# A change to a kernel

A Trainium2 kernel in raw Bass for eight cores. Each change is traced through the code before it is run; then its result is given, and at the end why.

## The inputs

From the reference program:

~~~python
kernel_name = 'mk_prb_d2_jaxref_1024_1e7640'
~~~

The reference program's inputs, by name, type and shape, before any split over the cores:

~~~text
L0_attn_x: float32 [8, 2048, 1024]
L0_attn_W_in: float32 [2048, 1024]
L0_attn_W_state: float32 [128, 1024]
L0_attn_W_dt: float32 [128, 1024]
L0_attn_b_dt: float32 [128]
L0_attn_A_log: float32 [128]
L0_attn_W_C: float32 [1024, 128]
L0_attn_D: float32 [1024]
L0_attn_W_out: float32 [1024, 1024]
L0_ffn_gate_w: float32 [8, 1024]
L0_ffn_w_gate: float32 [4096, 1024]
L0_ffn_w_up: float32 [4096, 1024]
L0_ffn_w_down: float32 [1024, 4096]
L0_ffn_A1: float32 [8, 16, 1024]
L0_ffn_B1: float32 [8, 4096, 16]
L0_ffn_A3: float32 [8, 16, 1024]
L0_ffn_B3: float32 [8, 4096, 16]
L0_ffn_A2: float32 [8, 16, 4096]
L0_ffn_B2: float32 [8, 1024, 16]
L1_attn_log_lambda: float32 [1024]
L1_attn_b_w: float32 [1024, 1024]
L1_attn_b_b: float32 [1024]
L1_attn_c_w: float32 [1024, 1024]
L1_attn_c_b: float32 [1024]
L1_ffn_gate_w: float32 [16, 1024]
L1_ffn_w1: float32 [16, 1024, 512]
L1_ffn_w2: float32 [16, 512, 1024]
L1_ffn_w3: float32 [16, 1024, 512]
L1_ffn_ws1: float32 [1024, 1024]
L1_ffn_ws2: float32 [1024, 1024]
L1_ffn_ws3: float32 [1024, 1024]
~~~

## The kernel

This version passes the check below. Parts that the changes do not touch are left out, as marked.

~~~python
import numpy as np
from contextlib import ExitStack
import concourse.bass as bass
import concourse.mybir as mybir
# ... lines 5 to 10 stand in the diff
AX = mybir.AxisListType
T = 2048
D = 1024
NT = T // 128
NTB = 4
NDC = 8
NFC = 32
E0, E1, R = 8, 16, 16
# ... lines 19 to 24 stand in the diff
    def __init__(self, handle, at):
        self.handle, self.at, self.total = handle, at, 0
    def inc(self, key, by=1):
        self.total += by
        self.at[key] = self.total
        return self.handle, by
    def val(self, key):
        return self.handle, self.at.get(key, 1)
# ... lines 33 to 35 left out
def _prep_weights(ins):
# ... lines 37 to 51 left out
    for k, nm in enumerate(("L0_ffn_w_gate", "L0_ffn_w_up")):
        wg = ins[nm].reshape(32, 128, 8, 128)
        st[:, :, k * 1024:(k + 1) * 1024] = wg.transpose(0, 3, 2, 1).reshape(32, 128, 1024)
    for k, nm in enumerate(("L0_ffn_B1", "L0_ffn_B3")):
# ... lines 56 to 77 left out
    v[:, 26] = 1e-5
# ... lines 79 to 89 stand in the diff
    return {k: np.ascontiguousarray(a, dtype=f) for k, a in w.items()}
_W_SHAPES = {
    "wun": [128, 8192], "wga": [128, 8192], "wsd": [128, 2048], "wc": [128, 1024],
    "wot": [128, 8192], "a13": [128, 2048], "gw0": [128, 64], "gw1": [128, 128],
# ... lines 94 to 100 stand in the diff
    values = {}
    _program(values)
    return _program(values)
def _program(values):
    nc = bass.Bass("TRN2", target_bir_lowering=False)
    x = nc.dram_tensor("x", [T, D], F32, kind="ExternalInput").ap()
    W = {nm: nc.dram_tensor(nm, sh, F32, kind="ExternalInput").ap()
         for nm, sh in _W_SHAPES.items()}
    out = nc.dram_tensor("out", [T, D], F32, kind="ExternalOutput").ap()
# ... lines 110 to 117 stand in the diff
    w0_sp = nc.dram_tensor("w0_sp", [128, 1024], F32, kind="Internal").ap()
    with ExitStack() as ctx:
        def sem(nm):
            return Count(ctx.enter_context(nc.semaphore(nm)), values.setdefault(nm, {}))
        top = 16512
        O_XNT = top
        O_WD = O_XNT + 32 * KB
        O_R = O_WD + 64 * KB
        O_STR = O_R + 64 * KB
# ... lines 127 to 129 left out
        O_RING = O_W0 + 4 * KB
        O_B2 = O_RING + 7 * KB
        O_XST1 = O_B2 + 2 * KB
        O_XNB1 = O_XST1 + 4 * KB
        O_SMALL = O_XNB1 + 2 * KB
        def at(nm, off, shape, dt=BF16):
            return nc.alloc_sbuf_tensor_at(nm, shape, dt, offset=off)
# ... lines 137 to 181 left out
        MM = [MALL[:, 1024 * k:1024 * k + 1024] for k in range(2)]
# ... lines 183 to 188 left out
        XST = [at("XST0", O_RING, [128, D], F32), at("XST1", O_XST1, [128, D], F32)]
        XNB = [at("XNB0", O_RING + 4 * KB, [128, D]), at("XNB1", O_XNB1, [128, D])]
# ... lines 191 to 208 stand in the diff
        PR = at("PR1", OG + 3 * KB, [128, 4, NT, 16], F32)
        PROD = at("PROD1", OG + 7 * KB, [128, 4, NT, 16], F32)
# ... lines 211 to 213 left out
        OG2 = OG + 11 * KB + 512
# ... lines 215 to 220 left out
        RK = at("RK1", OG2 + 1152, [128, 4, NT], F32)
        STK = at("STK1", OG2 + 1408, [128, 4, NT], F32)
# ... lines 223 to 248 stand in the diff
        VC = {"bdt": 0, "alog": 1, "dcol": 2, "ll": 10, "bb": 18, "eps": 26, "negrate": 27,
              "lam": 28, "oml": 36, "omlbb": 44, "t0": 52, "t1": 53, "rank16": 56, "rank8": 64,
              "rank4": 68}
        def vc(nm, w=1, j=0):
# ... lines 253 to 255 left out
        con_v = sem("constants_by_vector")
# ... lines 257 to 263 stand in the diff
        rs_ready = sem("rstd_step")
# ... lines 265 to 303 left out
        ac_ready = sem("act_ready")
        zm_v = sem("z_mixed")
        xp_in = [sem(f"x1p_tile_in{i}") for i in range(2)]
        dn_full = sem("down_in_psum")
# ... lines 308 to 312 left out
        xt1_full = sem("xn1_transposed_in_psum")
# ... lines 314 to 321 stand in the diff
        h_ready = sem("h_scanned")
        log1_full = sem("logits1_in_psum")
        log1_kept = sem("logits1_kept")
        g1_v = sem("gating1_step_by_vector")
# ... lines 326 to 333 stand in the diff
        ss_ready = sem("shared_silu_ready")
        sa_ready = sem("shared_act_ready")
        ew_in = [sem(f"expert_weights_in{i}") for i in range(NS)]
        xr_in = [sem(f"block_rows_in{i}") for i in range(2)]
        rt_full = sem("block_rows_transposed_in_psum")
        rt_ready = sem("block_rows_transposed")
        e1_full = sem("expert_h1_in_psum")
        e3_full = sem("expert_h3_in_psum")
        es_ready = sem("expert_silu_ready")
        ea_ready = sem("expert_rows_act_ready")
        at_full = sem("expert_act_transposed_in_psum")
# ... lines 345 to 353 stand in the diff
        def U(h, fc, tb2):
            return (h * NFC + fc) * 2 + tb2
        NU = 2 * NFC
        def sync_program(sync):
            sync.dma_start(out=vcon[:, :], in_=W["vcon"]).then_inc(*con_in.inc("vcon", 16))
            sync.dma_start(out=ident[:, :], in_=W["ident"]).then_inc(*con_in.inc("ident", 16))
# ... lines 360 to 368 left out
            for i in range(NT):
# ... lines 370 to 372 left out
                if i + 4 < NT:
                    sync.wait_ge(*xp_out[i % 4].val(i))
                    sync.dma_start(out=XS[i % 4][:, :], in_=x[(i + 4) * 128:(i + 5) * 128, :]
# ... lines 376 to 388 stand in the diff
                    sync.dma_start(out=XST[t % 2][:, :], in_=x1p[i * 128:(i + 1) * 128, :]
                                   ).then_inc(*xp_in[t % 2].inc(i, 16))
                if h == 1:
                    sync.wait_ge(*x1_out[1].val(7))
                    sync.wait_ge(*xn1_ready.val(7))
                    sync.wait_ge(*xn_out[1].val(7))
                load_x1p(1)
                sync.wait_ge(*ac_ready.val(U(h, NFC - 1, 1)))
                sync.wait_ge(*zz_full.val((U(h, NFC - 1, 1), 1)))
                sync.wait_ge(*zm_v.val((h, 1, 5)))
                load_x1p(0)
                if h == 0:
# ... lines 401 to 408 stand in the diff
                    sync.dma_start(out=x1d[i * 128:(i + 1) * 128, :], in_=XST[t % 2][:, :]
                                   ).then_inc(*x1_out[t % 2].inc(i, 16))
                    sync.wait_ge(*xn1_ready.val(i))
                    sync.dma_start(out=xnd[i * 128:(i + 1) * 128, :], in_=XNB[t % 2][:, :]
                                   ).then_inc(*xn_out[t % 2].inc(i, 16))
                    if t + 2 < 8:
                        sync.wait_ge(*x1_out[t % 2].val(i))
                        load_x1p(t + 2)
                if h == 0:
# ... lines 418 to 457 stand in the diff
                               ).then_inc(*p_out[i % 2].inc(i, 16))
                sync.wait_ge(*p_out[i % 2].val(i))
# ... lines 460 to 470 stand in the diff
                               in_=W["wd"][:, fc * 1024:(fc + 2) * 1024]).then_inc(*wd_in.inc(0, 16))
        def cast_expert(pool, n):
            e, (nm, off) = n // 3, (("w1", 0), ("w3", 4096), ("w2", 8192))[n % 3]
            pool.dma_start(out=wcat[e * 128:(e + 1) * 128, off:off + 4096], in_=W[nm][e]
                           ).then_inc(*wcat_out.inc(0, 16))
        def load_expert(pool, s, j):
            b = s * SL + j
            pool.indirect_dma_start(out=EW[s][:, :], out_offset=None, in_=wcat,
# ... lines 479 to 488 stand in the diff
# ... lines 489 to 491 left out
            pool.dma_start(out=WC[:, :], in_=W["wc"]).then_inc(*w_in["wc"].inc(0, 16))
# ... lines 493 to 511 left out
            for h in range(2):
                for fc in range(NFC):
                    n = h * NFC + fc
                    if n >= 3:
                        p = n - 3
                        pool.wait_ge(*zz_full.val((U(p // NFC, p % NFC, 1), 1)))
# ... lines 518 to 521 left out
                        if h == 0 and fc == 7:
                            for i in range(4):
# ... lines 524 to 572 stand in the diff
# ... lines 573 to 659 left out
            for n, (ec, tb) in enumerate(XB_ORDER):
                act.wait_ge(*xb_full.val(n))
# ... lines 662 to 666 left out
# ... lines 667 to 692 stand in the diff
                    act.activation(ES[p % 2][:, :], PS[1 + p % 2][:, :], AF.Silu).then_inc(*es_ready.inc(p))
# ... lines 694 to 705 stand in the diff
            if n >= 3:
                act.wait_ge(*a_ready.val(n - 3))
            if n == 4 * NFC:
                act.wait_ge(*x1_out[0].val(6))
                act.wait_ge(*xn_out[0].val(6))
            act.activation(SR[n % 3][:, :], PS[i % 2][:, :], AF.Silu).then_inc(*s_ready.inc(n))
        def ln1_scalar(act, i):
# ... lines 713 to 720 left out
# ... lines 721 to 728 stand in the diff
        def tensor_program(pe):
# ... lines 730 to 741 left out
            def fold():
                pe.wait_ge(*w_in["wsd"].val(0))
                pe.wait_ge(*w_in["wun"].val(0))
                for k in range(4):
                    for q in range(2):
                        dc = 2 * k + q
# ... lines 748 to 999 left out
        def layer1(pe):
# ... lines 1001 to 1009 left out
# ... lines 1010 to 1029 stand in the diff
                    m = pe.matmul(PS[ic % 2][:, :], lhsT=WS1[:, dc, ic * 128:(ic + 1) * 128],
                                  rhs=XNT[:, dc, tb * 512:(tb + 1) * 512], start=dc == 0, stop=dc == 7)
                m.then_inc(*s1_full.inc((tb, ic)))
# ... lines 1033 to 1039 stand in the diff
            def rows_transposed(p):
                pe.wait_ge(*xr_in[p % 2].val(p))
# ... lines 1042 to 1048 stand in the diff
                m.then_inc(*rt_full.inc(p))
            def first(p, lo, bank, full):
                w = EW[p % NS]
                for dc in range(8):
                    m = pe.matmul(PS[bank][:, :], lhsT=XRT[p % 2][:, dc, :],
# ... lines 1054 to 1062 stand in the diff
                        pe.wait_ge(*es_ready.val(p - 2))
                    first(p, 0, 1 + p % 2, e1_full)
                if p > 0:
                    pe.wait_ge(*ea_ready.val(p - 1))
                    if p >= 2:
                        pe.wait_ge(*at_ready.val(p - 2))
                    for ic in range(4):
# ... lines 1070 to 1103 stand in the diff
            vec.wait_ge(*con_in.val("ident"))
# ... lines 1105 to 1108 left out
            vec.tensor_tensor(vc("t1"), vc("t1"), vc("t0"), OP.add).then_inc(*con_v.inc("softplus"))
# ... lines 1110 to 1303 left out
        def down_vector(vec, h):
# ... lines 1305 to 1321 left out
            for t in range(8):
# ... lines 1323 to 1325 left out
                for dh in range(2):
                    n = 2 * i + dh
                    cols = slice(dh * 512, dh * 512 + 512)
# ... lines 1329 to 1349 left out
        def layer1_vector(vec):
            vec.wait_ge(*log1_full.val(15))
            vec.tensor_copy(SC[:, 0:8, :], LG1[:, :, :]).then_inc(*log1_kept.inc("h0"))
# ... lines 1353 to 1386 stand in the diff
                                   OP.mult, OP.add).then_inc(*h_ready.inc(ec))
        def top4(vec):
            def step(nm, instr):
                instr.then_inc(*g1_v.inc(nm))
                vec.wait_ge(*g1_v.val(nm))
# ... lines 1392 to 1423 left out
                step(("X", k), vec.scalar_tensor_tensor(CU[:, :, :], PR[:, k, :, :], -4.0, CU[:, :, :],
                                                        OP.mult, OP.add))
            step("sel", vec.tensor_scalar(SELB[:, :, :], CU[:, :, :], 0.0, None, OP.is_lt))
        def places(vec):
            def step(nm, instr):
                instr.then_inc(*g1_v.inc(nm))
# ... lines 1430 to 1436 stand in the diff
                                           first_rows.unsqueeze(1).broadcast_to([128, 16, 16]), OP.is_gt))
            step("blocks", vec.tensor_reduce(NBK[:, :], NBT[:, :, :], AX.X, OP.add))
            step("ends", vec.tensor_tensor_scan(END[:, :], one.broadcast_to([128, 16]), NBK[:, :], 0.0,
                                                OP.mult, OP.add))
            step("starts", vec.tensor_tensor(STA[:, :], END[:, :], NBK[:, :], OP.subtract))
            ranks = PS[5][:, 0:256].rearrange("p (t e) -> p t e", t=NT, e=16)
            step("rk0", vec.tensor_tensor(PROD[:, :, :, :], PR[:, :, :, :], of_slot(ranks), OP.mult))
            step("rk1", vec.tensor_reduce(RK[:, :, :], PROD[:, :, :, :], AX.X, OP.add))
            step("st0", vec.tensor_tensor(PROD[:, :, :, :], PR[:, :, :, :],
                                          STA[:, :].unsqueeze(1).unsqueeze(1).broadcast_to([128, 4, NT, 16]),
# ... lines 1447 to 1452 stand in the diff
            same = NEQ[:, :, :].rearrange("p s j -> p (s j)")
            step("eb0", vec.tensor_tensor(EBT[:, :, :], END[:, :].unsqueeze(1).broadcast_to([128, NB, 16]),
                                          block.unsqueeze(2).broadcast_to([128, NB, 16]), OP.is_le))
            step("eb", vec.tensor_reduce(flat, EBT[:, :, :], AX.X, OP.add))
            step("first", vec.memset(NEQ[:, :, 0:1], 0.0))
            step("same", vec.tensor_tensor(NEQ[:, :, 1:SL], EB[:, :, 1:SL], EB[:, :, 0:SL - 1], OP.is_equal))
            step("row", vec.tensor_scalar(flat, flat, 128.0, part, OP.mult, OP.add))
            step("wix", vec.scalar_tensor_tensor(WIX[:, :], same, float(NOT_IN), flat, OP.mult, OP.add))
        def shared_vector(vec, tb):
            if tb == 0:
                vec.wait_ge(*xb_full.val(31))
                vec.wait_ge(*h_ready.val(7))
            for ic in range(8):
# ... lines 1466 to 1472 stand in the diff
            x_ = XT[i % 2]
            for dh in range(2):
# ... lines 1475 to 1489 stand in the diff
            block.sync(sync_program)
            block.scalar(scalar_program)
# ... lines 1492 to 1507 left out
~~~

## The check

Each version is built for the chip and then run in the instruction-level simulator with its race detector on. The run must end, and the outputs must be finite and agree with the reference within bounds. A version can fail by a data race, a semaphore race, a deadlock, NaN or inf, wrong values, a read of memory that it has not written, or a refusal by the build. The simulator fills memory that was never written with NaN and refuses most reads of bytes that still belong to an earlier tile.

## Change 1, to the kernel above

~~~diff
--- before.py
+++ after.py
@@ -5,6 +5,7 @@
 from concourse.bass_utils import run_bass_kernel_spmd
 F32 = mybir.dt.float32
 BF16 = mybir.dt.bfloat16
+F16 = mybir.dt.float16
 U32 = mybir.dt.uint32
 AF = mybir.ActivationFunctionType
 OP = mybir.AluOpType
@@ -19,6 +20,7 @@
 KB = 1024
 NS, SL = 4, 20
 NB = NS * SL
+NP = NB - 1
 NOT_IN = 8192
 DT_TOP = float(np.log(np.expm1(10.0)))
 class Count:
@@ -79,11 +81,12 @@
     v[:, 56:72] = np.arange(16, 0, -1)
     w["vcon"] = v
     w["ident"] = np.eye(128, dtype=f)
-    g = np.zeros((128, 128), f)
+    g = np.zeros((128, 192), f)
     g[:, 0:16] = 128 * np.arange(16)
-    g[:, 16:96] = np.arange(80)
-    g[:, 96] = np.arange(128)
-    g[:, 97] = 1
+    g[:, 16] = np.arange(128)
+    g[:, 17] = 1
+    g[:, 32:48] = 128 * np.arange(16)[None, :] + np.arange(128)[:, None]
+    g[:, 64:192] = np.arange(128)
     w["gcon"] = g
     w["tri"] = np.triu(np.ones((128, 128), f), 1)
     w["ones"] = np.ones((128, 128), f)
@@ -94,7 +97,7 @@
     "st": [32, 128, 2432], "wd": [128, 32768], "b2": [128, 1024],
     "bw": [128, 8192], "cw": [128, 8192], "ws1": [128, 8192], "ws3": [128, 8192],
     "ws2": [128, 8192], "w1": [16, 128, 4096], "w3": [16, 128, 4096],
-    "w2": [16, 128, 4096], "cb": [1, 1024], "gcon": [128, 128], "tri": [128, 128],
+    "w2": [16, 128, 4096], "cb": [1, 1024], "gcon": [128, 192], "tri": [128, 128],
     "ones": [128, 128], "vcon": [128, 80], "ident": [128, 128],
 }
 def build():
@@ -110,8 +113,7 @@
     x1p = nc.dram_tensor("x1p", [T, D], F32, kind="Internal").ap()
     x1d = nc.dram_tensor("x1d", [T, D], F32, kind="Internal").ap()
     xnd = nc.dram_tensor("xnd", [T, D], BF16, kind="Internal").ap()
-    xsd = nc.dram_tensor("xsd", [NB * 128, D], BF16, kind="Internal").ap()
-    ysd = nc.dram_tensor("ysd", [NB * 128, D], F32, kind="Internal").ap()
+    ysd = nc.dram_tensor("ysd", [NP * 128, D], F32, kind="Internal").ap()
     wcat = nc.dram_tensor("wcat", [E1 * 128, 12288], BF16, kind="Internal").ap()
     xa_sp = nc.dram_tensor("xa_sp", [128, 4096], BF16, kind="Internal").ap()
     m_sp = nc.dram_tensor("m_sp", [128, 2048], BF16, kind="Internal").ap()
@@ -191,18 +193,14 @@
         BW = at("BW", O_STR, [128, 8, 1024])
         V = [at(f"V{i}", O_R + 8 * KB * i, [128, T], F32) for i in range(4)]
         H1 = at("H1", O_R + 32 * KB, [128, 8, T])
-        WS1 = at("WS1", O_WD, [128, 8, 1024])
-        WS3 = at("WS3", O_WD + 16 * KB, [128, 8, 1024])
-        XN1 = at("XN1", O_WD + 32 * KB, [128, NT, D])
-        SHA = [at(f"SHA{i}", (O_STR + 8 * KB * i) if i < 2 else (O_R + 8 * KB * i), [128, 8, 512])
-               for i in range(4)]
-        SS = [at(f"SS{i}", O_RING + KB * i, [128, 512]) for i in range(3)]
+        WS1 = at("WS1", O_STR + 22 * KB, [128, 8, 1024])
+        WS3 = at("WS3", O_WD + 48 * KB, [128, 8, 1024])
+        SHA = [at(f"SHA{i}", o, [128, 8, 512]) for i, o in enumerate(
+            (O_STR, O_XNT + 48 * KB, O_XNT + 72 * KB, O_XNT + 96 * KB))]
         LG1 = at("LG1", O_SMALL + 1472, [128, 8, 16], F32)
-        ZERO = at("ZERO", O_XNB1, [128, D])
-        GC = at("GC", O_RING + 6 * KB, [128, 128], F32)
-        TRI = at("TRI", O_RING + 6 * KB + 512, [128, 128])
-        ONE = at("ONE", O_RING + 6 * KB + 768, [128, 128])
-        OG = O_STR + 16 * KB
+        R1 = at("R1", O_WD, [128, 4, NT, 128], F16)
+        B1 = at("B1", O_WD + 16 * KB, [128, 4, NT, NB], F16)
+        OG = O_WD + 26 * KB
         SC = at("SC1", OG, [128, NT, 16], F32)
         CU = at("CU1", OG + KB, [128, NT, 16], F32)
         E1Q = at("EQ1", OG + 2 * KB, [128, NT, 16], F32)
@@ -223,26 +221,36 @@
         NBK = at("NBK1", OG2 + 1664, [128, 16], F32)
         END = at("END1", OG2 + 1728, [128, 16], F32)
         STA = at("STA1", OG2 + 1792, [128, 16], F32)
+        QQ = at("QQ1", OG2 + 1856, [128, 4, NT], F32)
+        RR = at("RR1", OG2 + 2112, [128, 4, NT], F32)
+        BL = at("BL1", OG2 + 2368, [128, 4, NT], F32)
         EB = at("EB1", OG2, [128, NS, SL], F32)
         NEQ = at("NEQ1", OG2 + 320, [128, NS, SL], F32)
+        OC = O_WD + 41 * KB
+        GC = at("GC", OC, [128, 192], F32)
+        TRI = at("TRI", OC + KB, [128, 128])
+        ONE = at("ONE", OC + KB + 256, [128, 128])
+        SS = [at(f"SS{i}", OC + (2 + i) * KB, [128, 512]) for i in range(3)]
         CK = at("CK1", O_SMALL + 1472, [128, 4, NT], F32)
         POS = at("POS1", O_SMALL + 1728, [128, 4, NT], U32)
         WIX = at("WIX1", O_SMALL + 2272, [128, NB], U32)
-        OS = (O_WD + 32 * KB, O_WD + 56 * KB, O_XNT + 40 * KB, O_XNT)
-        EW = [at(f"EW{i}", o, [128, 12288]) for i, o in enumerate(OS)]
-        OB = O_STR + 16 * KB
+        IDX = at("IDX1", O_XNB1 + 1280, [128, NB], U32)
+        EW = [at(f"EW{i}", O_WD + 24 * KB * i, [128, 12288]) for i in range(NS)]
+        OB = O_STR + 8 * KB
         XR = [at(f"XR{i}", OB + 2 * KB * i, [128, D]) for i in range(2)]
         XRT = [at(f"XRT{i}", OB + (4 + 2 * i) * KB, [128, 8, 128]) for i in range(2)]
         ES = [at(f"ES{i}", OB + (8 + i) * KB, [128, 512]) for i in range(2)]
         EA = [at(f"EA{i}", OB + (10 + i) * KB, [128, 512]) for i in range(2)]
         EAT = [at(f"EAT{i}", OB + (12 + i) * KB, [128, 4, 128]) for i in range(2)]
-        YB = [at(f"YB{i}", OB + (14 + 4 * i) * KB, [128, D], F32) for i in range(2)]
-        CB = at("CB", OB + 22 * KB, [128, D], F32)
-        CW = at("CW", O_XNT + 24 * KB, [128, 8, 1024])
-        WS2 = at("WS2", O_WD + 32 * KB, [128, 8, 1024])
-        XT = [at(f"XT{i}", O_WD + (48 + 4 * i) * KB, [128, D], F32) for i in range(2)]
-        YG = [at(f"YG{i}", (O_WD + (56 + 4 * i) * KB) if i < 6 else (O_XNT + (40 + 4 * (i - 6)) * KB),
-                 [128, D], F32) for i in range(12)]
+        YB = [at(f"YB{i}", O_STR + (38 + 2 * i) * KB, [128, 512], F32) for i in range(3)]
+        WS3B = at("WS3B", O_WD, [128, 8, 1024])
+        CW = at("CW", O_WD + 24 * KB, [128, 8, 1024])
+        WS2 = at("WS2", O_WD + 48 * KB, [128, 8, 1024])
+        NYG = 7
+        YG = [at(f"YG{i}", (O_WD + (72 + 4 * i) * KB) if i < 6 else OB, [128, D], F32) for i in range(NYG)]
+        XT = [at(f"XT{i}", OB + (4 + 4 * i) * KB, [128, D], F32) for i in range(2)]
+        CB = at("CB", O_STR + 38 * KB, [128, D], F32)
+        S2R = [at(f"SP{i}", O_STR + (42 + i) * KB, [128, 512]) for i in range(3)]
         PS = [ctx.enter_context(nc.psum_tensor(f"PS{i}", [128, 512], F32)) for i in range(8)]
         def pb(i):
             return PS[i][:, :].bitcast(BF16)
@@ -257,7 +265,7 @@
         idb_ready = sem("identity_cast")
         w_in = {nm: sem("in_" + nm) for nm in
                 ("gw0", "gw1", "wun", "wsd", "wga", "wc", "wot", "a13", "b2", "bw", "cw",
-                 "ws1", "ws3", "ws2", "tri", "ones")}
+                 "ws1", "ws3", "ws3b", "ws2", "tri", "ones")}
         wd_in = sem("in_wd")
         xs_in = [sem(f"x_tile_in{i}") for i in range(8)]
         x_stats = sem("x_stats")
@@ -314,8 +322,6 @@
         xnt1_ready = sem("xnt1_ready")
         x1_out = [sem(f"x1_stored{i}") for i in range(2)]
         xn_out = [sem(f"xn1_stored{i}") for i in range(2)]
-        zero_ready = sem("zeros_ready")
-        zeros_out = sem("rows_zeroed")
         wcat_out = sem("expert_weights_cast")
         xb_full = sem("xb_in_psum")
         v_ready = sem("v_ready")
@@ -326,8 +332,8 @@
         g1_s = sem("gating1_step_by_scalar")
         gcon_in = sem("routing_constants_in")
         rank_full = sem("ranks_in_psum")
-        xn1_in = sem("xn1_rows_in")
-        rows_out = sem("rows_scattered")
+        b1_ready = sem("blocks_one_hot")
+        inv_full = sem("tokens_of_rows_in_psum")
         cb_in = sem("c_b_in")
         s1_full = sem("shared_h1_in_psum")
         s3_full = sem("shared_h3_in_psum")
@@ -345,9 +351,9 @@
         at_ready = sem("expert_act_transposed")
         ey_full = sem("expert_out_in_psum")
         ey_ready = sem("expert_out_kept")
-        y_out = [sem(f"expert_out_stored{i}") for i in range(2)]
+        y_out = [sem(f"expert_out_stored{i}") for i in range(3)]
         xt_in = [sem(f"x1_tile_in{i}") for i in range(2)]
-        yg_in = [sem(f"expert_rows_in{i}") for i in range(12)]
+        yg_in = [sem(f"expert_rows_in{i}") for i in range(NYG)]
         p_full = sem("layer1_out_in_psum")
         p_v = sem("layer1_out_step")
         p_out = [sem(f"out_stored{i}") for i in range(2)]
@@ -376,13 +382,6 @@
                                    ).then_inc(*xs_in[i % 4].inc(("again", i + 4), 16))
             for i in range(4):
                 sync.wait_ge(*xp_out[i].val(12 + i))
-            sync.wait_ge(*zero_ready.val(0))
-            flat = xsd.rearrange("(p r) d -> p (r d)", p=128)
-            for c in range(10):
-                sync.dma_start(out=flat[:, c * 8192:(c + 1) * 8192].rearrange("p (r d) -> p r d", r=8, d=D),
-                               in_=ZERO[:, :].unsqueeze(1).broadcast_to([128, 8, D])
-                               ).then_inc(*zeros_out.inc(0, 16))
-            sync.wait_ge(*zeros_out.val(0))
             for h in range(2):
                 def load_x1p(t):
                     i = 8 * h + t
@@ -401,8 +400,6 @@
                     sync.wait_ge(*spill.val(("xa",)))
                     sync.dma_start(out=XAALL[:, :], in_=xa_sp).then_inc(*xa_in.inc(0, 16))
                     sync.dma_start(out=W0B[:, :], in_=w0_sp).then_inc(*w0_in.inc(0, 16))
-                else:
-                    sync.dma_start(out=GC[:, :], in_=W["gcon"]).then_inc(*gcon_in.inc(0, 16))
                 for t in range(8):
                     i = 8 * h + t
                     sync.wait_ge(*x1_ready.val(2 * i + 1))
@@ -418,40 +415,25 @@
                     sync.wait_ge(*dn_full.val(15))
                     sync.dma_start(out=MALL[:, :], in_=m_sp).then_inc(*m_in.inc(0, 16))
             sync.wait_ge(*dn_full.val(31))
-            sync.wait_ge(*xn_out[0].val(14))
-            sync.wait_ge(*xn_out[1].val(15))
-            for i in range(NT):
-                sync.dma_start(out=XN1[:, i, :], in_=xnd[i * 128:(i + 1) * 128, :]
-                               ).then_inc(*xn1_in.inc(0, 16))
-            sync.wait_ge(*rows_out.val(0))
-            sync.wait_ge(*g1_v.val("c"))
-            sync.wait_ge(*g1_v.val("wix"))
-            sync.wait_ge(*x1_out[0].val(14))
-            sync.wait_ge(*x1_out[1].val(15))
-            sync.wait_ge(*sa_ready.val(31))
-            sync.dma_start(out=CB[:, :], in_=W["cb"].broadcast_to([128, D])).then_inc(*cb_in.inc(0, 16))
-            def load_rows(p):
+            sync.dma_start(out=GC[:, :], in_=W["gcon"]).then_inc(*gcon_in.inc(0, 16))
+            for i in range(2):
+                sync.wait_ge(*x1_out[i].val(14 + i))
+                sync.wait_ge(*xn_out[i].val(14 + i))
+            for p in range(NP):
                 b = (p % NS) * SL + p // NS
-                sync.dma_start(out=XR[p % 2][:, :], in_=xsd[b * 128:(b + 1) * 128, :]
-                               ).then_inc(*xr_in[p % 2].inc(p, 16))
-            def store_rows(p):
-                b = (p % NS) * SL + p // NS
-                sync.wait_ge(*ey_ready.val((p, 1)))
-                sync.dma_start(out=ysd[b * 128:(b + 1) * 128, :], in_=YB[p % 2][:, :]
-                               ).then_inc(*y_out[p % 2].inc(p, 16))
-            load_rows(0)
-            load_rows(1)
-            for p in range(NB):
-                if p + 2 < NB:
-                    sync.wait_ge(*rt_full.val(p))
-                    load_rows(p + 2)
-                if p > 0:
-                    store_rows(p - 1)
-            store_rows(NB - 1)
-            sync.wait_ge(*ey_full.val((NB - 4, 1)))
+                for dh in range(2):
+                    n = 2 * p + dh
+                    sync.wait_ge(*ey_ready.val(n))
+                    sync.dma_start(out=ysd[b * 128:(b + 1) * 128, dh * 512:(dh + 1) * 512], in_=YB[n % 3][:, :]
+                                   ).then_inc(*y_out[n % 3].inc(n, 16))
+            sync.wait_ge(*ea_ready.val(NP - 1))
+            sync.wait_ge(*at_ready.val(NP - 1))
             for i in range(2):
                 sync.dma_start(out=XT[i][:, :], in_=x1d[i * 128:(i + 1) * 128, :]
                                ).then_inc(*xt_in[i].inc(i, 16))
+            for n in range(2 * NP - 3, 2 * NP):
+                sync.wait_ge(*y_out[n % 3].val(n))
+            sync.dma_start(out=CB[:, :], in_=W["cb"].broadcast_to([128, D])).then_inc(*cb_in.inc(0, 16))
             for i in range(NT):
                 sync.wait_ge(*p_v.val((i, "y3")))
                 sync.dma_start(out=out[i * 128:(i + 1) * 128, :], in_=XT[i % 2][:, :]
@@ -460,11 +442,11 @@
                 if i + 2 < NT:
                     sync.dma_start(out=XT[i % 2][:, :], in_=x1d[(i + 2) * 128:(i + 3) * 128, :]
                                    ).then_inc(*xt_in[i % 2].inc(i + 2, 16))
-        def load_w(pool, nm, dst, n, by):
+        def load_w(pool, nm, dst, n, by, signal=None):
             flat = dst[:, :, :].rearrange("p a b -> p (a b)")
             for c in range(0, n, by):
                 pool.dma_start(out=flat[:, c:c + by], in_=W[nm][:, c:c + by]
-                               ).then_inc(*w_in[nm].inc(0, 16))
+                               ).then_inc(*w_in[signal or nm].inc(0, 16))
         def load_wd(pool, lo, hi):
             for fc in range(lo, hi, 2):
                 pool.dma_start(out=WD[:, fc:fc + 2, :].rearrange("p a b -> p (a b)"),
@@ -479,10 +461,10 @@
                                     in_offset=bass.IndirectOffsetOnAxis(ap=WIX[:, b:b + 1], axis=0),
                                     bounds_check=last_row[0], oob_is_err=False
                                     ).then_inc(*ew_in[s].inc(j, 16))
+        CAST_AT = list(range(14, NFC, 3)) + list(range(NFC + 4, 2 * NFC, 3))
         last_row = []
         def gpsimd_program(pool):
             last_row.append(pool.to_reg(E1 * 128 - 1))
-            pool.memset(ZERO[:, :], 0.0).then_inc(*zero_ready.inc(0))
             pool.wait_ge(*xs_in[3].val(3))
             load_w(pool, "wsd", WSD, 2048, 2048)
             load_w(pool, "wun", WUN, 8192, 2048)
@@ -524,49 +506,76 @@
                                 pool.wait_ge(*xp_out[i].val(12 + i))
                         if h == 0 and 7 <= fc < 11:
                             load_wd(pool, 24 + 2 * (fc - 7), 26 + 2 * (fc - 7))
-                        if 12 <= n < 60:
-                            cast_expert(pool, n - 12)
+                        if n in CAST_AT:
+                            cast_expert(pool, CAST_AT.index(n))
+                        if n == NFC + 2:
+                            for t in range(8):
+                                pool.wait_ge(*dn_full.val(2 * t + 1))
+                                cast_expert(pool, len(CAST_AT) + 2 * t)
+                                cast_expert(pool, len(CAST_AT) + 2 * t + 1)
             pool.wait_ge(*zz_full.val((U(1, NFC - 1, 1), 1)))
             load_w(pool, "bw", BW, 8192, 2048)
-            pool.wait_ge(*ac_ready.val(U(1, NFC - 1, 1)))
+            done = len(CAST_AT) + 16
+            for n in range(done, 48):
+                pool.wait_ge(*dn_full.val(17 + 2 * ((n - done) // 2)))
+                cast_expert(pool, n)
+            pool.wait_ge(*dn_full.val(31))
             pool.dma_start(out=TRI[:, :], in_=W["tri"]).then_inc(*w_in["tri"].inc(0, 16))
             pool.dma_start(out=ONE[:, :], in_=W["ones"]).then_inc(*w_in["ones"].inc(0, 16))
-            pool.wait_ge(*dn_full.val(31))
+            pool.wait_ge(*x1_out[0].val(14))
+            pool.wait_ge(*xn_out[0].val(14))
+            pool.wait_ge(*xt1_full.val(14))
             load_w(pool, "ws1", WS1, 8192, 2048)
             load_w(pool, "ws3", WS3, 8192, 2048)
-            pool.wait_ge(*xn1_in.val(0))
-            pool.wait_ge(*zeros_out.val(0))
-            pool.wait_ge(*g1_v.val("pos"))
-            for k in range(4):
-                for i in range(NT):
-                    pool.indirect_dma_start(out=xsd, out_offset=bass.IndirectOffsetOnAxis(
-                        ap=POS[:, k, i:i + 1], axis=0), in_=XN1[:, i, :], in_offset=None
-                    ).then_inc(*rows_out.inc(0, 16))
+            pool.wait_ge(*g1_v.val("b1"))
+            pool.tensor_tensor(B1[:, :, :, :], B1[:, :, :, :],
+                               GC[:, 32:48].unsqueeze(1).unsqueeze(3).broadcast_to([128, 4, NT, NB]), OP.mult
+                               ).then_inc(*b1_ready.inc(0))
+            def load_rows(p):
+                b = (p % NS) * SL + p // NS
+                pool.indirect_dma_start(out=XR[p % 2][:, :], out_offset=None, in_=xnd,
+                                        in_offset=bass.IndirectOffsetOnAxis(ap=IDX[:, b:b + 1], axis=0)
+                                        ).then_inc(*xr_in[p % 2].inc(p, 16))
             pool.wait_ge(*g1_v.val("wix"))
             pool.wait_ge(*wcat_out.val(0))
-            pool.wait_ge(*rows_out.val(0))
+            pool.wait_ge(*inv_full.val(0))
+            pool.wait_ge(*g1_v.val("idx"))
+            pool.wait_ge(*xb_full.val(31))
+            for i in range(2):
+                pool.wait_ge(*xn_out[i].val(14 + i))
+                load_rows(i)
             load_expert(pool, 0, 0)
+            pool.wait_ge(*sa_ready.val(7))
+            pool.wait_ge(*ss_ready.val(7))
+            load_expert(pool, 1, 0)
             pool.wait_ge(*h_ready.val(7))
-            load_expert(pool, 1, 0)
-            pool.wait_ge(*s3_full.val((3, 7)))
+            pool.wait_ge(*s3_full.val((0, 7)))
             load_expert(pool, 2, 0)
             load_expert(pool, 3, 0)
-            load_w(pool, "cw", CW, 8192, 2048)
-            for p in range(NS, NB):
-                pool.wait_ge(*ey_full.val((p - NS, 1)))
-                load_expert(pool, p % NS, p // NS)
-            pool.wait_ge(*ey_full.val((NB - 4, 1)))
-            load_w(pool, "ws2", WS2, 8192, 2048)
-            for i in range(2):
-                pool.wait_ge(*y_out[i].val(NB - 2 + i))
+            for p in range(NP):
+                if p + 2 < NP:
+                    pool.wait_ge(*rt_full.val(p))
+                    load_rows(p + 2)
+                if 1 <= p and p + 3 < NP:
+                    pool.wait_ge(*ey_full.val(2 * (p - 1) + 1))
+                    load_expert(pool, (p + 3) % NS, (p + 3) // NS)
+            for s, nm, dst in ((3, "", None), (0, "ws3", WS3B), (1, "cw", CW), (2, "ws2", WS2)):
+                if dst is not None:
+                    last = max(p for p in range(NP) if p % NS == s)
+                    pool.wait_ge(*ey_full.val(2 * last + 1))
+                    load_w(pool, nm, dst, 8192, 2048, "ws3b" if nm == "ws3" else nm)
+            for n in range(2 * NP - 3, 2 * NP):
+                pool.wait_ge(*y_out[n % 3].val(n))
+            pool.wait_ge(*ey_full.val(2 * NP - 1))
+            pool.wait_ge(*rt_full.val(NP - 1))
             for i in range(NT):
                 for k in range(4):
                     n = 4 * i + k
-                    if n >= 12:
-                        pool.wait_ge(*p_v.val(((n - 12) // 4, f"y{(n - 12) % 4}")))
-                    pool.indirect_dma_start(out=YG[n % 12][:, :], out_offset=None, in_=ysd,
+                    if n >= NYG:
+                        pool.wait_ge(*p_v.val(((n - NYG) // 4, f"y{(n - NYG) % 4}")))
+                    pool.indirect_dma_start(out=YG[n % NYG][:, :], out_offset=None, in_=ysd,
                                             in_offset=bass.IndirectOffsetOnAxis(ap=POS[:, k, i:i + 1], axis=0)
-                                            ).then_inc(*yg_in[n % 12].inc(n, 16))
+                                            ).then_inc(*yg_in[n % NYG].inc(n, 16))
         def scalar_program(act):
             act.wait_ge(*con_in.val("ident"))
             act.activation(vc("t0"), vc("alog"), AF.Abs).then_inc(*con_s.inc("abs"))
@@ -667,26 +676,33 @@
                 if n == 3:
                     act.wait_ge(*g1_v.val("shift"))
                     act.activation(SC[:, :, :], SC[:, :, :], AF.Exp).then_inc(*g1_s.inc("exp"))
-            for n in range(32):
-                act.wait_ge(*s1_full.val((n // 8, n % 8)))
-                if n >= 3:
-                    act.wait_ge(*sa_ready.val(n - 3))
-                elif n == 0:
-                    act.wait_ge(*x1_out[0].val(14))
-                    act.wait_ge(*xn_out[0].val(14))
-                act.activation(SS[n % 3][:, :], PS[n % 2][:, :], AF.Silu).then_inc(*ss_ready.inc(n))
-            act.wait_ge(*rows_out.val(0))
-            act.wait_ge(*g1_v.val("c"))
-            act.wait_ge(*g1_v.val("wix"))
+            def shared_silu(tb):
+                ring = SS if tb == 0 else S2R
+                for ic in range(8):
+                    n = 8 * tb + ic
+                    act.wait_ge(*s1_full.val((tb, ic)))
+                    if n >= 3:
+                        act.wait_ge(*sa_ready.val(n - 3))
+                    elif n == 0:
+                        act.wait_ge(*dn_full.val(31))
+                    if n == 8:
+                        act.wait_ge(*y_out[(2 * NP - 1) % 3].val(2 * NP - 1))
+                        act.wait_ge(*y_out[(2 * NP - 2) % 3].val(2 * NP - 2))
+                        act.wait_ge(*xr_in[(NP - 1) % 2].val(NP - 1))
+                        act.wait_ge(*xr_in[(NP - 2) % 2].val(NP - 2))
+                    act.activation(ring[n % 3][:, :], PS[n % 2][:, :], AF.Silu).then_inc(*ss_ready.inc(n))
+            shared_silu(0)
             def rows_transposed(p):
                 act.wait_ge(*rt_full.val(p))
                 if p >= 2:
                     act.wait_ge(*e3_full.val(p - 2))
+                else:
+                    act.wait_ge(*xb_full.val(31))
                 act.copy(XRT[p % 2][:, :, :], pb(0).rearrange("p (c t) -> p c t", c=8, t=128)
                          ).then_inc(*rt_ready.inc(p))
             rows_transposed(0)
-            for p in range(NB + 1):
-                if p < NB:
+            for p in range(NP + 1):
+                if p < NP:
                     act.wait_ge(*e1_full.val(p))
                     if p >= 2:
                         act.wait_ge(*ea_ready.val(p - 2))
@@ -694,12 +710,14 @@
                 if p > 0:
                     act.wait_ge(*at_full.val(p - 1))
                     if p >= 3:
-                        act.wait_ge(*ey_full.val((p - 3, 1)))
+                        act.wait_ge(*ey_full.val(2 * (p - 3) + 1))
                     act.copy(EAT[(p - 1) % 2][:, :, :],
                              pb(5)[:, 0:512].rearrange("p (c t) -> p c t", c=4, t=128)
                              ).then_inc(*at_ready.inc(p - 1))
-                if p + 1 < NB:
+                if p + 1 < NP:
                     rows_transposed(p + 1)
+            for tb in range(1, NTB):
+                shared_silu(tb)
         def silu_unit(act, i, k):
             n = 2 * i + k
             act.wait_ge(*(d1_full if k else c1_full).val(i))
@@ -721,8 +739,6 @@
             if i % 8 >= 2:
                 act.wait_ge(*xt1_full.val(i - 2))
                 act.wait_ge(*xn_out[p].val(i - 2))
-            elif i == 1:
-                act.wait_ge(*zeros_out.val(0))
             act.activation(XNB[p][:, :], XST[p][:, :], AF.Identity, bias=NM1[:, p:p + 1],
                            scale=RS1[:, p:p + 1]).then_inc(*xn1_ready.inc(i))
         XB_ORDER = [(0, 0), (0, 1), (0, 2), (0, 3)] + [(ec, tb) for ec in range(1, 8) for tb in range(4)]
@@ -1010,20 +1026,36 @@
             ranks(pe)
             for n in range(16, 32):
                 xb(pe, n)
+            pe.wait_ge(*g1_v.val("r1"))
+            pe.wait_ge(*b1_ready.val(0))
+            for k in range(4):
+                for i in range(NT):
+                    m = pe.matmul(PS[7][:, 0:NB], lhsT=R1[:, k, i, :], rhs=B1[:, k, i, :],
+                                  start=k + i == 0, stop=k == 3 and i == NT - 1)
+            m.then_inc(*inv_full.inc(0))
             pe.wait_ge(*w_in["ws1"].val(0))
             pe.wait_ge(*w_in["ws3"].val(0))
             for n in range(27, 32):
                 pe.wait_ge(*v_ready.val(XB_ORDER[n]))
-            for tb in range(NTB):
-                shared(pe, tb)
+            shared(pe, 0, WS3)
             experts(pe)
+            pe.wait_ge(*w_in["ws3b"].val(0))
+            shared(pe, 1, WS3B)
             pe.wait_ge(*w_in["cw"].val(0))
             pe.wait_ge(*w_in["ws2"].val(0))
-            for n in range(32):
-                out1(pe, n)
-        def shared(pe, tb):
+            for tb in range(NTB):
+                pe.wait_ge(*sa_ready.val(8 * tb + 7))
+                for n in range(8 * tb, 8 * tb + 8):
+                    out1(pe, n)
+                if tb + 2 < NTB:
+                    shared(pe, tb + 2, WS3B)
+        def shared(pe, tb, w3):
             for ic in range(8):
                 n = 8 * tb + ic
+                if n == 8:
+                    pe.wait_ge(*rt_ready.val(NP - 1))
+                    pe.wait_ge(*es_ready.val(NP - 1))
+                    pe.wait_ge(*ea_ready.val(NP - 1))
                 if n >= 2:
                     pe.wait_ge(*ss_ready.val(n - 2))
                 for dc in range(8):
@@ -1033,7 +1065,7 @@
                 if n >= 2:
                     pe.wait_ge(*sa_ready.val(n - 2))
                 for dc in range(8):
-                    m = pe.matmul(PS[2 + ic % 2][:, :], lhsT=WS3[:, dc, ic * 128:(ic + 1) * 128],
+                    m = pe.matmul(PS[2 + ic % 2][:, :], lhsT=w3[:, dc, ic * 128:(ic + 1) * 128],
                                   rhs=XNT[:, dc, tb * 512:(tb + 1) * 512], start=dc == 0, stop=dc == 7)
                 m.then_inc(*s3_full.inc((tb, ic)))
         def experts(pe):
@@ -1042,7 +1074,7 @@
                 if p >= 1:
                     pe.wait_ge(*rt_ready.val(p - 1))
                 else:
-                    pe.wait_ge(*ss_ready.val(31))
+                    pe.wait_ge(*ss_ready.val(7))
                 for dc in range(8):
                     m = pe.transpose(pb(0)[:, dc * 128:(dc + 1) * 128], XR[p % 2][:, dc * 128:(dc + 1) * 128],
                                      identb[:, :])
@@ -1054,9 +1086,9 @@
                                   rhs=w[:, lo + dc * 512:lo + (dc + 1) * 512], start=dc == 0, stop=dc == 7)
                 m.then_inc(*full.inc(p))
             rows_transposed(0)
-            pe.wait_ge(*sa_ready.val(31))
-            for p in range(NB + 1):
-                if p < NB:
+            pe.wait_ge(*sa_ready.val(7))
+            for p in range(NP + 1):
+                if p < NP:
                     pe.wait_ge(*ew_in[p % NS].val(p // NS))
                     pe.wait_ge(*rt_ready.val(p))
                     if p >= 2:
@@ -1070,34 +1102,35 @@
                         m = pe.transpose(pb(5)[:, ic * 128:(ic + 1) * 128],
                                          EA[(p - 1) % 2][:, ic * 128:(ic + 1) * 128], identb[:, :])
                     m.then_inc(*at_full.inc(p - 1))
-                if p < NB:
+                if p + 1 < NP:
+                    rows_transposed(p + 1)
+                if p < NP:
                     if p >= 2:
                         pe.wait_ge(*ea_ready.val(p - 2))
                     first(p, 4096, 3 + p % 2, e3_full)
                 if p > 0:
                     pe.wait_ge(*at_ready.val(p - 1))
                     for dh in range(2):
+                        n = 2 * (p - 1) + dh
                         if p >= 2:
-                            pe.wait_ge(*ey_ready.val((p - 2, dh)))
+                            pe.wait_ge(*ey_ready.val(n - 2))
                         for ic in range(4):
                             lo = 8192 + ic * 1024 + dh * 512
                             m = pe.matmul(PS[6 + dh][:, :], lhsT=EAT[(p - 1) % 2][:, ic, :],
                                           rhs=EW[(p - 1) % NS][:, lo:lo + 512], start=ic == 0, stop=ic == 3)
-                        m.then_inc(*ey_full.inc((p - 1, dh)))
-                if p + 1 < NB:
-                    rows_transposed(p + 1)
+                        m.then_inc(*ey_full.inc(n))
         def out1(pe, n):
             i, dh = n // 2, n % 2
             if n >= 4:
                 pe.wait_ge(*p_v.val(((n - 4) // 2, f"p{n % 2}")))
             else:
-                pe.wait_ge(*rt_ready.val(NB - 1))
-                pe.wait_ge(*ea_ready.val(NB - 1))
+                pe.wait_ge(*at_ready.val(NP - 1))
+                pe.wait_ge(*ey_ready.val(2 * NP - 1))
             for ec in range(8):
-                pe.matmul(PS[n % 4][:, :], lhsT=H1[:, ec, i * 128:(i + 1) * 128],
+                pe.matmul(PS[4 + n % 4][:, :], lhsT=H1[:, ec, i * 128:(i + 1) * 128],
                           rhs=CW[:, ec, dh * 512:(dh + 1) * 512], start=ec == 0, stop=False)
             for ic in range(8):
-                m = pe.matmul(PS[n % 4][:, :], lhsT=SHA[i // 4][:, ic, (i % 4) * 128:(i % 4 + 1) * 128],
+                m = pe.matmul(PS[4 + n % 4][:, :], lhsT=SHA[i // 4][:, ic, (i % 4) * 128:(i % 4 + 1) * 128],
                               rhs=WS2[:, ic, dh * 512:(dh + 1) * 512], start=False, stop=ic == 7)
             m.then_inc(*p_full.inc(n))
         def vector_program(vec):
@@ -1353,34 +1386,39 @@
             vec.tensor_copy(SC[:, 8:16, :], PS[5][:, 0:128].rearrange("p (a b) -> p a b", a=8, b=16)
                             ).then_inc(*log1_kept.inc(1))
             top4(vec)
-            for ec in range(4):
+            scan1(vec, 0)
+            scan1(vec, 1)
+            places(vec)
+            for ec in range(2, 6):
                 scan1(vec, ec)
-            places(vec)
-            for ec in range(4, 8):
+            vec.wait_ge(*inv_full.val(0))
+            vec.wait_ge(*xn_out[1].val(15))
+            vec.tensor_copy(IDX[:, :], PS[7][:, 0:NB]).then_inc(*g1_v.inc("idx"))
+            for ec in range(6, 8):
                 scan1(vec, ec)
-            for tb in range(NTB):
-                shared_vector(vec, tb)
-            for p in range(NB + 1):
-                if p < NB:
+            shared_vector(vec, 0)
+            for p in range(NP + 1):
+                if p < NP:
                     vec.wait_ge(*es_ready.val(p))
                     vec.wait_ge(*e3_full.val(p))
                     if p >= 2:
                         vec.wait_ge(*at_full.val(p - 2))
-                    elif p == 0:
-                        vec.wait_ge(*rows_out.val(0))
                     vec.tensor_tensor(EA[p % 2][:, :], PS[3 + p % 2][:, :], ES[p % 2][:, :], OP.mult
                                       ).then_inc(*ea_ready.inc(p))
                 if p > 0:
-                    q = p - 1
-                    if q >= 2:
-                        vec.wait_ge(*y_out[q % 2].val(q - 2))
                     for dh in range(2):
-                        vec.wait_ge(*ey_full.val((q, dh)))
-                        vec.tensor_copy(YB[q % 2][:, dh * 512:(dh + 1) * 512], PS[6 + dh][:, :]
-                                        ).then_inc(*ey_ready.inc((q, dh)))
+                        n = 2 * (p - 1) + dh
+                        if n >= 3:
+                            vec.wait_ge(*y_out[n % 3].val(n - 3))
+                        vec.wait_ge(*ey_full.val(n))
+                        vec.tensor_copy(YB[n % 3][:, :], PS[6 + dh][:, :]).then_inc(*ey_ready.inc(n))
+            shared_vector(vec, 1)
             vec.wait_ge(*cb_in.val(0))
-            for i in range(NT):
-                out1_vector(vec, i)
+            for tb in range(NTB):
+                for i in range(4 * tb, 4 * tb + 4):
+                    out1_vector(vec, i)
+                if tb + 2 < NTB:
+                    shared_vector(vec, tb + 2)
         def scan1(vec, ec):
             vec.wait_ge(*v_ready.val((ec, 3)))
             vec.tensor_tensor_scan(H1[:, ec, :], vc("lam", 1, ec).broadcast_to([128, T]), V[ec % 4][:, :], 0.0,
@@ -1430,7 +1468,7 @@
                 vec.wait_ge(*g1_v.val(nm))
             def of_slot(a):
                 return a.unsqueeze(1).broadcast_to([128, 4, NT, 16])
-            first_rows, block, part, one = GC[:, 0:16], GC[:, 16:96], GC[:, 96:97], GC[:, 97:98]
+            first_rows, block, part, one = GC[:, 0:16], GC[:, 64:64 + NB], GC[:, 16:17], GC[:, 17:18]
             vec.wait_ge(*gcon_in.val(0))
             vec.wait_ge(*rank_full.val(0))
             step("full", vec.tensor_tensor(NBT[:, :, :], PS[6][:, 0:16].unsqueeze(2).broadcast_to([128, 16, 16]),
@@ -1447,6 +1485,19 @@
                                           OP.mult))
             step("st1", vec.tensor_reduce(STK[:, :, :], PROD[:, :, :, :], AX.X, OP.add))
             step("pos", vec.scalar_tensor_tensor(POS[:, :, :], STK[:, :, :], 128.0, RK[:, :, :], OP.mult, OP.add))
+            over = PROD[:, :, :, 0:15]
+            step("over", vec.tensor_tensor(over, RK[:, :, :].unsqueeze(3).broadcast_to([128, 4, NT, 15]),
+                                           GC[:, 1:16].unsqueeze(1).unsqueeze(1).broadcast_to([128, 4, NT, 15]),
+                                           OP.is_ge))
+            step("q", vec.tensor_reduce(QQ[:, :, :], over, AX.X, OP.add))
+            step("blk", vec.tensor_tensor(BL[:, :, :], STK[:, :, :], QQ[:, :, :], OP.add))
+            vec.tensor_tensor(B1[:, :, :, :], block.unsqueeze(1).unsqueeze(1).broadcast_to([128, 4, NT, NB]),
+                              BL[:, :, :].unsqueeze(3).broadcast_to([128, 4, NT, NB]), OP.is_equal
+                              ).then_inc(*g1_v.inc("b1"))
+            step("rr", vec.scalar_tensor_tensor(RR[:, :, :], QQ[:, :, :], -128.0, RK[:, :, :], OP.mult, OP.add))
+            vec.tensor_tensor(R1[:, :, :, :], GC[:, 64:192].unsqueeze(1).unsqueeze(1).broadcast_to([128, 4, NT, 128]),
+                              RR[:, :, :].unsqueeze(3).broadcast_to([128, 4, NT, 128]), OP.is_equal
+                              ).then_inc(*g1_v.inc("r1"))
             step("c0", vec.tensor_tensor(PROD[:, :, :, :], PR[:, :, :, :], of_slot(SC[:, :, :]), OP.mult))
             step("c", vec.tensor_reduce(CK[:, :, :], PROD[:, :, :, :], AX.X, OP.add))
             flat = EB[:, :, :].rearrange("p s j -> p (s j)")
@@ -1466,7 +1517,7 @@
                 n = 8 * tb + ic
                 vec.wait_ge(*ss_ready.val(n))
                 vec.wait_ge(*s3_full.val((tb, ic)))
-                vec.tensor_tensor(SHA[tb][:, ic, :], PS[2 + ic % 2][:, :], SS[n % 3][:, :], OP.mult
+                vec.tensor_tensor(SHA[tb][:, ic, :], PS[2 + ic % 2][:, :], (SS if tb == 0 else S2R)[n % 3][:, :], OP.mult
                                   ).then_inc(*sa_ready.inc(n))
         def out1_vector(vec, i):
             vec.wait_ge(*xt_in[i % 2].val(i))
@@ -1475,15 +1526,15 @@
                 n = 2 * i + dh
                 cols = slice(dh * 512, dh * 512 + 512)
                 vec.wait_ge(*p_full.val(n))
-                vec.tensor_tensor(x_[:, cols], PS[n % 4][:, :], x_[:, cols], OP.add
+                vec.tensor_tensor(x_[:, cols], PS[4 + n % 4][:, :], x_[:, cols], OP.add
                                   ).then_inc(*p_v.inc((i, f"p{dh}")))
             vec.wait_ge(*p_v.val((i, "p1")))
             vec.tensor_tensor(x_[:, :], x_[:, :], CB[:, :], OP.add).then_inc(*p_v.inc((i, "cb")))
             vec.wait_ge(*p_v.val((i, "cb")))
             for k in range(4):
                 n = 4 * i + k
-                vec.wait_ge(*yg_in[n % 12].val(n))
-                vec.scalar_tensor_tensor(x_[:, :], YG[n % 12][:, :], CK[:, k, i:i + 1], x_[:, :], OP.mult, OP.add
+                vec.wait_ge(*yg_in[n % NYG].val(n))
+                vec.scalar_tensor_tensor(x_[:, :], YG[n % NYG][:, :], CK[:, k, i:i + 1], x_[:, :], OP.mult, OP.add
                                          ).then_inc(*p_v.inc((i, f"y{k}")))
                 vec.wait_ge(*p_v.val((i, f"y{k}")))
         with nc.Block() as block:
~~~

### Trace

1. Hunks in order.
 - F16 and NP = 79 are added. `gcon` widens to 192 columns, `xsd` goes, and `ysd` has 79*128 rows.
 - The SBUF map moves: WS1, WS3, SHA, R1, B1, OG, QQ/RR/BL, GC/TRI/ONE/SS, IDX, EW, OB, three 2 KB YB, WS3B, CW, WS2, YG (7), XT, CB, S2R.
 - Semaphores: `ws3b`, `b1_ready` and `inv_full` are new, `y_out` has three, and the zero, scatter and `xn1_in` ones go.
 - Sync: zeroing, row loads and scatter waits go; the store loop is per half row.
 - Pool: casts are rescheduled, a B1 product and gathers from `xnd` are added, and weights reload after the experts.
 - Scalar, tensor and vector: shared block 0 runs before the experts and blocks 1 to 3 after; `out1` uses banks 4 to 7; `places` builds one-hots.

2. Is 79 blocks enough? 8192 slots and 16 experts give at most (8192 + 16*127)/128 = 79.9, hence 79. In `b = (p % NS) * SL + p // NS`, p=0 gives 0, p=75 gives 78, p=78 gives 59; only b=79 (p=79) is dropped. `ysd` rows end at 79*128. This closes.

3. Are the inverse indices exact? `g[:, 32:48]` reaches 2047, exact in fp16; R1 holds 0 or 1. Each (block, row) gets at most one term, and unfilled rows yield token 0, a valid row. `over` compares ranks with 128..1920, so q is 0..15 and rr is 0..127. `block` is GC 64:144 = 0..79, `part` column 16, `one` column 17. Operands have three free dims, and the pool product stays in SBUF. Values hold.

4. O_WD map in KB: R1 0-16, B1 16-26 (4*16*80*2 = 10240), OG 26, OG2 37.5 with BL ending at 37.5 KB + 2624 B (about 40.1), GC 41-41.75, TRI/ONE 42-42.5, SS 43-46, WS3 48-64. GC, TRI and ONE loads wait `dn_full.val(31)`, when WD is spent. EW0 (0-24) waits `inv_full`; EW1 (24-48) waits `sa_ready.val(7)`, `ss_ready.val(7)` and `wix`; EW2 (48-72) and EW3 (72-96) wait `h_ready.val(7)` and `s3_full.val((0, 7))`. H1 begins at 96. All closed by those lines.

5. After the experts: WS3B 0-16, SHA1 16-24, CW 24-40, SHA2 40-48, WS2 48-64, SHA3 64-72, YG0-5 72-96. Each reload waits for the last `ey_full` of its slot (p=76 gives 153). PE waits `ws3b` before shared 1 and `cw`, `ws2` before shared 2, so SHA writes follow. YG waits `ey_full.val(157)`; YG6 over XR waits `rt_full.val(78)`; XT over XRT/ES/EA waits `ea_ready` and `at_ready` of 78.

6. Can the casts miss or block? CAST_AT has 6 + 10 = 16 entries; n=34 casts 16..31, the tail 32..47, waiting up to `dn_full` 31. All 48 once. At n=34 the pool waits `dn_full` 15, which depends on half 0 only. No cycle there.

7. Vector waits `inv_full` after scan 5. PE must first finish xb 16..31; ec 7 reuses V3, which needs h 3, already scanned. The pool product needs b1 from `places`, earlier still. Expert loop: transpose p+1 needs xr p+1, loaded in pool trip p-1 after `ey_full` of p-2, one PE trip earlier. No deadlock.

8. PSUM: shared 1 on banks 0-3 waits `rt_ready`, `es_ready`, `ea_ready` of 78. `out1` on 4-7 waits `at_ready.val(78)` and `ey_ready.val(157)`. Bank 7's IDX copy precedes the first expert output through `idx`, `xr_in` and the transpose. Earlier users of bank 7 lie in omitted lines.

9. O_STR map: SHA0 0-8, XR 8-12, XRT 12-16, ES/EA/EAT 16-22, WS1 22-38, YB0 38-40, YB1 40-42, YB2 42-44; later CB 38-42, S2R0 42-43, S2R1 43-44, S2R2 44-45. So S2R0 and S2R1 lie on YB2. Which store last reads YB2? n runs 0..157: 155 % 3 = 2, 156 % 3 = 0, 157 % 3 = 1. It is n=155.

10. Does the first S2R write wait for that store? Scalar at n=8 waits `y_out[(2 * NP - 1) % 3].val(2 * NP - 1)`, i.e. `y_out[1]` for 157, and `y_out[0]` for 156. Those are YB1 and YB0, which S2R does not touch. n=8 writes `ring[2]` (8 % 3 = 2) at 44-45; n=9 writes S2R0, n=10 S2R1. These two land on YB2 with no wait on `y_out[2]` for 155.

11. Is there another path? n=9 also waits `s1_full((1, 1))` and `sa_ready.val(6)`. PE's shared 1 waits `ws3b`, which the pool issues before its own three-way `y_out` wait. Vector writes of 155..157 wait stores 152..154. Sync issues store 156 without waiting for 155; its wait for all three guards CB only. No semaphore path carries 155 to scalar.

12. Could the shared queue order it? The Trainium skill's DMA page says completion is not FIFO per issuing engine in general; yet it also says a strongly ordered increment lands after every earlier write of that SDMA engine. Stores 155 and 156 both span 128 partitions and use all 16 engines, so 156's full count would imply 155 landed on the chip. Whether the race detector credits that is not printed; other reuses on sync, such as `sync.wait_ge(*x1_out[t % 2].val(i))` before reloading XST, use an explicit wait.

13. A similar place: vector waits `xn_out[1].val(15)` but not `x1_out[1].val(15)` before YB. The `xr_in` wait before S2R suggests that IDX, in XNB1, lies near 44, which would put XST1 under YB. The base offsets are omitted, so this remains a possibility.

14. Weighing: arithmetic, capacity and waits for progress hold. The leading fault is the unordered pair of store 155 reading YB2 and scalar's S2R0/S2R1 writes, with step 13 as a possible earlier one of the same kind. The forecast is a data race report; the remaining doubt is a detector that accepts queue order between the equal stores.

Verdict before the run: it fails with a data race (chance of passing: 42 in 100).

### Result

The version passed the check.

## Why change 1 passed

A near version failed with a data race:

~~~text
RaceCondition: Single-core race (core 0)
WRITE(WS1_125) without proper synchronization with prior op READ(XNB0_117) which is PE instruction #5129, but this WRITE is only synchronized with PE instructions through #5128. The current op is SDMA packets on SWDGE queue 0 (qPoolDynamic) engines 0,1,2,3,4,5,6,7,8,9,10,11,12,13,14,15 (#158 on engine 0).
Prior Instruction I-13144 :  PE Matmult out=[dt.bfloat16@PS6_set:[[1024, 128], [1, 128]]] in=[dt.bfloat16@identb_s_45_set:[[128, 128], [1, 128]], dt.bfloat16@XNB0_117_set:[[1024, 128], [1, 128]]] start_tensor_calc=True stop_tensor_calc=True is_transpose=True tile_size=(128, 128) tile_position=(0, 0) 
[cut]
~~~

From that version to this one:

~~~diff
--- before.py
+++ after.py
@@ -114,5 +114,5 @@
     x1d = nc.dram_tensor("x1d", [T, D], F32, kind="Internal").ap()
     xnd = nc.dram_tensor("xnd", [T, D], BF16, kind="Internal").ap()
-    ysd = nc.dram_tensor("ysd", [NB * 128, D], F32, kind="Internal").ap()
+    ysd = nc.dram_tensor("ysd", [NP * 128, D], F32, kind="Internal").ap()
     wcat = nc.dram_tensor("wcat", [E1 * 128, 12288], BF16, kind="Internal").ap()
     xa_sp = nc.dram_tensor("xa_sp", [128, 4096], BF16, kind="Internal").ap()
@@ -525,4 +525,5 @@
             pool.wait_ge(*x1_out[0].val(14))
             pool.wait_ge(*xn_out[0].val(14))
+            pool.wait_ge(*xt1_full.val(14))
             load_w(pool, "ws1", WS1, 8192, 2048)
             load_w(pool, "ws3", WS3, 8192, 2048)
~~~

It holds, first, where the change most exposes old data. `WS1` moves to `O_STR + 22 * KB`, and the near version's message shows that this covers `XNB0`. Among the accesses that must end before Pool overwrites the tiles are the x1 store, the xn1 store and the PE transposes of `XNB0`. The passing code waits on `x1_out[0].val(14)`, `xn_out[0].val(14)` and `xt1_full.val(14)`.

The near version lacked the last wait. Its message names the `WS1` write against a PE transpose reading `XNB0`, instruction #5129, while the write was ordered only after #5128. That transpose is likely tile 14's, whose completion `xt1_full` signals. The missing wait accounts for this pair.

The second risk is `S2R` over `YB`. Scalar waits for stores 157 and 156, while 155 reads `YB2`. The DMA page's rule is that when a later descriptor on one engine's queue completes, an earlier one has finished reading. All three stores come from sync, have 128 rows on both sides and use 16 engines, so 156's full count means 155 has finished reading `YB2`. That rests on the skill page; the simulator's pass agrees, though how its detector credits the order is not printed.

On a chip. No chip run of this version is shown, and a pass in the simulator leaves that open.

The trace in hindsight. Step 14 went wrong: it made store 155 against `S2R` the leading fault and forecast a race. The facts in step 12 hold; it named the ordering of equal 16-engine stores, then left it as doubt about the detector. It set against it the warning that completion is not FIFO per engine, which concerns transfers using different numbers of engines. Only reading had to be finished, and `in_=YB[n % 3][:, :]` is a read, so the page's guarantee for reads closes it.

Step 13 closes likewise: vector waits `xn_out[1].val(15)`, and sync issues the `x1d` store of that tile before the `xnd` store, over the same 128 rows.

No step visited the `WS1` load against the XST0 and XNB0 readers. Step 9 listed WS1 at 22-38 and stopped, though the three waits before `load_w(pool, "ws1", WS1, 8192, 2048)` are printed.

Step 7 also misstates a wait: `load_rows(p + 1)` runs in pool trip p-1 after `ey_full` of p-3, since that trip's own `ey_full` wait comes afterwards. No deadlock follows.

To carry over. When a buffer moves over a staging tile, list every reader of that tile, DMA stores and PE transposes alike, and find a wait for each. Where a later store's wait stands in for an earlier one, check that both use the same queue and the same engines, and whether only the earlier read must be finished.
